# A change to a kernel

A Trainium2 kernel in raw Bass. Each change is traced through the code before it is run; then its result is given, and at the end why.

## The inputs

The reference program's inputs, by name, type and shape:

~~~text
x: float32 [3125, 128]
src: int32 [100000]
dst: int32 [100000]
edge_type_200: int32 [100000]
edge_weight1: float32 [100000, 1]
L0_gnn_V1: float32 [8, 128, 128]
L0_gnn_comp1: float32 [200, 8]
L0_gnn_loop1: float32 [128, 128]
L0_gnn_bias1: float32 [128]
L0_gnn_V2: float32 [8, 128, 128]
L0_gnn_comp2: float32 [200, 8]
L0_gnn_loop2: float32 [128, 128]
L0_gnn_bias2: float32 [128]
L1_gnn_W1: float32 [128, 128]
L1_gnn_b1: float32 [128]
L1_gnn_W2: float32 [128, 128]
L1_gnn_b2: float32 [128]
~~~

## The kernel

This version passes the check below. Parts that the changes do not touch are left out, as marked.

~~~python
from contextlib import ExitStack
import concourse.bass as bass
import numpy as np
from concourse import mybir
ALU = mybir.AluOpType
ACT = mybir.ActivationFunctionType
AX = mybir.AxisListType
F32, F16, BF16, I32 = mybir.dt.float32, mybir.dt.float16, mybir.dt.bfloat16, mybir.dt.int32
P = 128
N, D, E, R, NB = 3125, 128, 100000, 200, 8
GROUPS = -(-N // P)
LAST_ROWS = N - (GROUPS - 1) * P
TILES = 784
GATHERED = -(-E // P)
RAW = 7
XG = 5
LATE = 18
EARLY_BLOCKS = LATE - 1
EARLY_PER_GROUP = 4
EARLY_SLABS = 24
SLOTS = 5
FIRST_SLOTS = 3
CARRIED_SLABS, CARRIED_BLOCKS = 2, 20
PARTS_BIAS = SLOTS - 2
FIRST_TILES = 32
CHUNK = 8
SLOTS_RING = 8
RING = SLOTS_RING * CHUNK
CHUNKS = TILES // CHUNK
CPG = 4
NODES = P // CPG
SRC_BLOCKS = GROUPS
TW = 7
MAX_AT = NODES - 1
CN = MAX_AT + TW
MARGIN = CN + 2
ZW = MARGIN + P + CN + 1
KEYS = SRC_BLOCKS * TW
BANK_BLOCKS = (13, 12)
PE_ROW = CHUNK + 2
ET = 8
ET_CHUNKS = TILES // ET
RH = R // 2
PAD_DST = 4000
EPS = 1e-5
def after(eng, sem, value):
    if isinstance(value, int) and value <= 0:
        return
    eng.wait_ge(sem, value)
def begun_early(g):
    return not isinstance(g, int) or g < EARLY_SLABS
def is_group(g, number):
    return isinstance(g, int) and g == number
class Chain:
    def __init__(self, eng, sem, base=0):
        self.eng, self.sem, self.at, self.count = eng, sem, base, 0
    def link(self, ins):
        self.at, self.count = self.at + 1, self.count + 1
        ins.then_inc(self.sem, 1)
        self.eng.wait_ge(self.sem, self.at)
def semaphore(nc, t, ctx, name):
    if t.second_branch and t.numbers:
        return ctx.enter_context(nc.semaphore(name, num=t.numbers.pop()))
    made = ctx.enter_context(nc.semaphore(name))
    if t.first_branch:
        t.numbers.append(made.num)
    return made
def flat(ap):
    return ap.rearrange("p a b -> p (a b)")
def one(ap, g):
    if isinstance(g, int):
        return ap[:, g, :]
    return ap[:, bass.ds(g, 1), :].rearrange("p a b -> p (a b)")
def prepare(nc, io, t):
    x, src, dst, norm = io["x"], io["src"], io["dst"], io["edge_weight1"]
    with ExitStack() as ctx:
        sb = lambda n, s, d: ctx.enter_context(nc.sbuf_tensor("pre_" + n, s, d))
        sem = lambda n: ctx.enter_context(nc.semaphore("pre_" + n))
# ... lines 79 to 93 left out
        ps = lambda n: ctx.enter_context(nc.psum_tensor("pre_" + n, [P, 512], F32))
# ... lines 95 to 109 left out
        def edge_loads(eng, raw, flat_dram, done):
            eng.dma_start(raw[:, 0:RAW - 1, :], flat_dram[0:full].rearrange("(c q e) -> q c e", q=P, e=P)).then_inc(done, 16)
            eng.dma_start(raw[0:rows, RAW - 1, :], flat_dram[full:full + rows * P].rearrange("(q e) -> q e", e=P)).then_inc(done, 16)
            eng.dma_start(raw[rows:rows + 1, RAW - 1, 0:tail], flat_dram[full + rows * P:E].rearrange("(q e) -> q e", q=1)).then_inc(done, 16)
        @block.sync
        def _(sp):
# ... lines 116 to 133 left out
            for i, name in enumerate(("L0_gnn_bias1", "L0_gnn_bias2")):
                sp.dma_start(t.bias_row[i][:, :], io[name].rearrange("(a n) -> a n", a=1)).then_inc(w_in, 16)
            for i, name in enumerate(("L1_gnn_b1", "L1_gnn_b2")):
                sp.dma_start(t.bias_all[i][:, :], io[name].rearrange("(a n) -> a n", a=1).to_broadcast([P, D])).then_inc(w_in, 16)
# ... lines 138 to 143 left out
            def relu(c):
                act.wait_ge(scale_ready, c + 1)
                for g in range(c * XG, (c + 1) * XG):
                    ins = nc.scalar.activation(t.H[:, g, :], t.X[:, g, :], ACT.Relu, bias=shift[:, g:g + 1],
                                               scale=rstd[:, g:g + 1])
                ins.then_inc(h_ready, 1)
# ... lines 150 to 161 left out
        def _(pool):
# ... lines 163 to 167 left out
            g.memset(t.ident[:, :], 0.0).then_inc(consts_set, 1)
            g.memset(t.ones[:, :], 1.0).then_inc(consts_set, 1)
            g.memset(t.zero16[:, :], 0.0).then_inc(consts_set, 1)
            g.memset(t.ones16[:, :], 1.0).then_inc(consts_set, 1)
# ... lines 172 to 177 left out
            io_ = lambda out, pattern, base=0, cm=0: g.iota(out, pattern=pattern, base=base, channel_multiplier=cm,
                                                           allow_small_or_imprecise_dtypes=True).then_inc(consts_set, 1)
            io_(t.iota[:, :], [[1, KEYS]])
            io_(t.iota128[:, :], [[1, P]])
# ... lines 182 to 201 left out
            def turn(blocks, ps_pair, done):
                for c in range(RAW):
                    ins = m.transpose(ps_pair[c // 4][:, c % 4 * P:(c % 4 + 1) * P], blocks[:, c, :], t.ident[:, :])
                ins.then_inc(done, 1)
# ... lines 206 to 218 left out
        def _(dve):
            v = nc.vector
            k = Chain(dve, ve)
            def finish_scale(c):
                cols = slice(c * XG, (c + 1) * XG)
                dve.wait_ge(sd_ready, c + 1)
                k.link(v.reciprocal(rstd[:, cols], rstd[:, cols]))
                v.scalar_tensor_tensor(out=shift[:, cols], in0=mv[:, cols, 0], scalar=-1.0, in1=rstd[:, cols],
                                       op0=ALU.mult, op1=ALU.mult).then_inc(scale_ready, 1)
            for c in range(GROUPS // XG):
                groups = range(c * XG, (c + 1) * XG)
# ... lines 230 to 235 left out
                k.link(ins)
                v.tensor_scalar(rstd[:, c * XG:(c + 1) * XG], mv[:, c * XG:(c + 1) * XG, 1], EPS, None, ALU.add).then_inc(var_ready, 1)
                if c:
                    finish_scale(c - 1)
# ... lines 240 to 247 left out
            v.tensor_tensor(diag[0][:, :, :], t.ident[:, :].unsqueeze(1).to_broadcast(cols),
                            t_min[:, :].unsqueeze(2).to_broadcast(cols), ALU.mult).then_inc(low_ready, 1)
            dve.wait_ge(dst_t, 1)
            last = dst_f[:, RAW - 1, :]
            k.link(v.scalar_tensor_tensor(out=last, in0=last, scalar=float(PAD_DST - 1), in1=last, op0=ALU.is_lt, op1=ALU.mult))
            k.link(v.tensor_reduce(t_max[:, :], dst_f[:, :, :], AX.X, ALU.max))
            v.tensor_tensor(diag[1][:, :, :], t.ident[:, :].unsqueeze(1).to_broadcast(cols),
                            t_max[:, :].unsqueeze(2).to_broadcast(cols), ALU.mult).then_inc(high_ready, 1)
            k.link(v.tensor_single_scalar(ia[:, :], t.idx[:, :], 7, ALU.logical_shift_right))
            v.tensor_copy(fa[:, :], ia[:, :])
# ... lines 258 to 311 left out
class Coefficients:
    def __init__(self, nc, io, t, ctx, name):
        self.nc, self.io, self.t = nc, io, t
        sem = lambda n: semaphore(nc, t, ctx, f"{name}_{n}")
        self.etype = ctx.enter_context(nc.sbuf_tensor(f"{name}_types", [RH, 2, ET * P], I32))
        self.onehot = ctx.enter_context(nc.sbuf_tensor(f"{name}_onehot", [RH, 2, 2, ET * P], BF16))
        self.ps = ctx.enter_context(nc.psum_tensor(f"{name}_ps", [P, 512], F32))
        self.etype_in = [sem(f"types_in{s}") for s in range(4)]
        self.onehot_ready, self.product_done, self.coef_ready = sem("onehot_ready"), sem("product_done"), sem("coef_ready")
    def load(self, eng, m, s):
        after(eng, self.onehot_ready, m - 1)
        count = ET * P if not isinstance(m, int) else min(ET * P, E - m * ET * P)
        rows = self.io["edge_type_200"].rearrange("(a n) -> a n", a=1)
        eng.dma_start(self.etype[:, s % 2, 0:count], rows[:, bass.ds(m * ET * P, count)].to_broadcast([RH, count]))\
           .then_inc(self.etype_in[s], 16)
    def make_onehot(self, eng, m, quarter_m, s):
        after(eng, self.product_done, m - 1)
        eng.wait_ge(self.etype_in[s], (quarter_m + 1) * 16)
        for h in range(2):
            ins = self.nc.vector.tensor_scalar(self.onehot[:, s % 2, h, :], self.etype[:, s % 2, :], self.t.type_id[0:RH, h:h + 1],
                                               None, ALU.is_equal)
        ins.then_inc(self.onehot_ready, 1)
    def multiply(self, eng, m, s):
        after(eng, self.coef_ready, m)
        eng.wait_ge(self.onehot_ready, m + 1)
        for e in range(ET):
            for h in range(2):
                for part in range(3):
                    ins = self.nc.tensor.matmul(self.ps[:, e * 2 * NB:(e + 1) * 2 * NB], self.onehot[:, s, h, e * P:(e + 1) * P],
                                                self.t.comp[:, part, h, :], start=(h == 0 and part == 0),
                                                stop=(h == 1 and part == 2))
        ins.then_inc(self.product_done, 1)
    def scale(self, eng, m):
        eng.wait_ge(self.product_done, m + 1)
        for l in range(2):
            ins = self.nc.vector.tensor_tensor(self.t.coef[l][:, bass.ds(m * ET, ET), :],
                                               self.ps[:, 0:ET * 2 * NB].rearrange("p (e l b) -> p l e b", l=2, b=NB)[:, l, :, :],
                                               self.t.norm[:, bass.ds(m * ET, ET)].unsqueeze(2).to_broadcast([P, ET, NB]), ALU.mult)
        ins.then_inc(self.coef_ready, 1)
class Finish:
    def __init__(self, nc, t, ctx, name, layer, whole=True):
        self.nc, self.t, self.layer = nc, t, layer
        sb = lambda n, s, d: ctx.enter_context(nc.sbuf_tensor(f"{name}_{n}", s, d))
        sem = lambda n: semaphore(nc, t, ctx, f"{name}_{n}")
        self.sem_passed = sem("passed")
        self.ZT = sb("ZT", [P, NB, P], F32) if whole else None
        self.h_stage, self.hT = sb("h_stage", [P, P], F32), sb("hT", [P, P], F32)
        self.ps_h = ctx.enter_context(nc.psum_tensor(f"{name}_ps_h", [P, 512], F32))
        self.ps_o = ctx.enter_context(nc.psum_tensor(f"{name}_ps_o", [P, 512], F32))
        self.staged, self.turned, self.hT_ready = sem("staged"), sem("turned"), sem("hT_ready")
        self.out_done, self.h_new, self.rows_out = sem("out_done"), sem("h_new"), sem("rows_out")
        if layer == 1:
            self.xs, self.hn, self.r = sb("xs", [P, P], F32), sb("hn", [P, P], F32), sb("r", [P, P], F32)
            self.hp, self.parts, self.hnT = sb("hp", [P, P], F32), sb("parts", [P, 3, P], BF16), sb("hnT", [P, P], F32)
            self.stats, self.mv, self.roots = sb("stats", [P, 6], F32), sb("mv", [P, 2], F32), sb("roots", [P, 2], F32)
            self.xs_ready, self.xs_kept, self.var_ready, self.sd_ready = sem("xs_ready"), sem("xs_kept"), sem("var_ready"), sem("sd_ready")
            self.hn_ready, self.hn_turned, self.hnT_ready = sem("hn_ready"), sem("hn_turned"), sem("hnT_ready")
            self.w1_done, self.parts_ready, self.parts_kept = sem("w1_done"), sem("parts_ready"), sem("parts_kept")
            self.chain = sem("chain")
    def hold(self, act, sem, value):
        if isinstance(value, int) and value <= 0:
            return
        act.wait_ge(sem, value)
        act.sem_inc(self.sem_passed, 1)
    def act_stage(self, act, g):
        self.hold(act, self.turned, g)
        self.nc.scalar.activation(self.h_stage[:, :], one(self.t.H, g), ACT.Copy).then_inc(self.staged, 1)
    def act_hT(self, act, g):
        self.hold(act, self.out_done, g)
        self.hold(act, self.turned, g + 1)
        self.nc.scalar.activation(self.hT[:, :], self.ps_h[:, 0:P], ACT.Copy).then_inc(self.hT_ready, 1)
    def pe_turn(self, pe, g):
        after(pe, self.hT_ready, g)
        pe.wait_ge(self.staged, g + 1)
        self.nc.tensor.transpose(self.ps_h[:, 0:P], self.h_stage[:, :], self.t.ident[:, :]).then_inc(self.turned, 1)
    def pe_out(self, pe, g, ZT):
        t, m = self.t, self.nc.tensor
        after(pe, self.h_new if self.layer == 0 else self.parts_ready, g)
        pe.wait_ge(self.hT_ready, g + 1)
        for b in range(NB):
            m.matmul(self.ps_o[:, 0:P], ZT[:, b, :], t.V[self.layer][:, b, :], start=(b == 0), stop=False)
        m.matmul(self.ps_o[:, 0:P], self.hT[:, :], t.W[self.layer][:, :], start=False, stop=False)
        m.matmul(self.ps_o[:, 0:P], t.ones[0:1, :], t.bias_row[self.layer][:, :], start=False, stop=True)\
         .then_inc(self.out_done, 1)
    def pe_turn_new(self, pe, g):
        pe.wait_ge(self.hn_ready, g + 1)
        self.nc.tensor.transpose(self.ps_h[:, P:2 * P], self.hn[:, :], self.t.ident[:, :]).then_inc(self.hn_turned, 1)
    def pe_w1(self, pe, g):
        pe.wait_ge(self.hnT_ready, g + 1)
        self.nc.tensor.matmul(self.ps_o[:, P:2 * P], self.hnT[:, :], self.t.W[2][:, :], start=True, stop=True).then_inc(self.w1_done, 1)
    def act_relu(self, act, g, rows_dram):
        self.hold(act, self.out_done, g + 1)
        self.nc.scalar.activation(one(self.t.H, g), self.ps_o[:, 0:P], ACT.Relu).then_inc(self.h_new, 1)
        self.hold(act, self.h_new, g + 1)
        act.dma_start(rows_dram[bass.ds(g * P, P), :], one(self.t.H, g)).then_inc(self.rows_out, 16)
    def act_x(self, act, g):
        self.hold(act, self.xs_ready, g + 1)
        self.nc.scalar.activation(one(self.t.X, g), self.xs[:, :], ACT.Copy).then_inc(self.xs_kept, 1)
        self.hold(act, self.var_ready, g + 1)
        self.nc.scalar.activation(self.roots[:, :], self.roots[:, :], ACT.Sqrt).then_inc(self.sd_ready, 1)
    def act_hnT(self, act, g):
        self.hold(act, self.w1_done, g)
        self.hold(act, self.hn_turned, g + 1)
        self.nc.scalar.activation(self.hnT[:, :], self.ps_h[:, P:2 * P], ACT.Copy).then_inc(self.hnT_ready, 1)
    def act_parts(self, act, g, rows_dram=None):
        t, s = self.t, self.nc.scalar
        self.hold(act, self.parts_ready, g + 1)
        s.activation(one(t.HP[0], g), self.hp[:, :], ACT.Copy).then_inc(self.parts_kept, 1)
        out = t.S[0][:, bass.ds(g, 1), :, :].rearrange("p a b c -> p (a b) c")
        s.activation(out, self.parts[:, :, :], ACT.Copy).then_inc(self.parts_kept, 1)
        if rows_dram is not None:
            self.hold(act, self.parts_kept, 2 * (g + 1))
            act.dma_start(rows_dram[bass.ds(g * P, P), :], one(t.HP[0], g)).then_inc(self.rows_out, 16)
    def dve_x(self, dve, g):
        t, v = self.t, self.nc.vector
        self.k = Chain(dve, self.chain, 8 * g)
        after(dve, self.xs_kept, g)
        dve.wait_ge(self.out_done, g + 1)
        v.tensor_tensor(self.xs[:, :], self.ps_o[:, 0:P], one(t.X, g), ALU.add).then_inc(self.xs_ready, 1)
        dve.wait_ge(self.xs_ready, g + 1)
        self.k.link(v.bn_stats(self.stats[:, :], self.xs[:, :]))
        dve.sem_inc(self.sem_passed, 1)
        self.k.link(v.bn_aggr(self.mv[:, :], self.stats[:, :]))
        v.tensor_scalar(self.roots[:, 0:1], self.mv[:, 1:2], EPS, None, ALU.add)
        v.tensor_scalar(self.roots[:, 1:2], t.deg[:, bass.ds(g, 1)], 1.0, None, ALU.add).then_inc(self.var_ready, 1)
    def dve_norm(self, dve, g):
        t, v, k = self.t, self.nc.vector, self.k
        dve.wait_ge(self.sd_ready, g + 1)
        k.link(v.reciprocal(self.roots[:, :], self.roots[:, :]))
        v.tensor_scalar(t.dinv[:, bass.ds(g, 1)], self.roots[:, 1:2], 1.0, None, ALU.mult)
        k.link(v.tensor_scalar(self.r[:, :], self.xs[:, :], self.mv[:, 0:1], self.roots[:, 0:1], ALU.subtract, ALU.mult))
        v.tensor_scalar(self.hn[:, :], self.r[:, :], 0.0, None, ALU.max).then_inc(self.hn_ready, 1)
    def dve_parts(self, dve, g):
        t, v, k = self.t, self.nc.vector, Chain(dve, self.chain, 8 * g + 4)
        after(dve, self.parts_kept, 2 * g)
        dve.wait_ge(self.w1_done, g + 1)
        k.link(v.tensor_scalar(self.hp[:, :], self.ps_o[:, P:2 * P], self.roots[:, 1:2], None, ALU.mult))
        split(v, k, self.hp, self.r, self.parts, self.parts_ready)
        assert self.k.count == 4 and k.count == 4
def split(v, k, whole, r, parts, done):
    k.link(v.tensor_scalar(parts[:, 0, :], whole[:, :], 1.0, None, ALU.mult))
    k.link(v.tensor_tensor(r[:, :], whole[:, :], parts[:, 0, :], ALU.subtract))
    k.link(v.tensor_scalar(parts[:, 1, :], r[:, :], 1.0, None, ALU.mult))
    v.tensor_tensor(parts[:, 2, :], r[:, :], parts[:, 1, :], ALU.subtract).then_inc(done, 1)
def relational_layer(nc, io, t, layer, rows_in, rows_out):
    name = f"rel{layer}"
    with ExitStack() as ctx:
        sb = lambda n, s, d: ctx.enter_context(nc.sbuf_tensor(f"{name}_{n}", s, d))
        sem = lambda n: semaphore(nc, t, ctx, f"{name}_{n}")
        ps = lambda n: ctx.enter_context(nc.psum_tensor(f"{name}_{n}", [P, 512], F32))
        idx = [sb(f"idx{i}", [P, n * CHUNK], I32) for i, n in enumerate((2, 2, 4))]
        C = [sb(f"C{i}", [P, CHUNK, NB, TW], F32) for i in range(2)]
        ZT = [sb(f"ZT{i}", [P, NB, ZW], F32) for i in range(2)]
        fin = Finish(nc, t, ctx, name, layer, whole=False)
# ... lines 466 to 474 left out
        if layer == 0:
            M = [sb(f"M{i}", [P, CHUNK, KEYS], BF16) for i in range(2)]
            lo = [sb(f"lo{i}", [P, CHUNK, P], BF16) for i in range(2)]
            A = [sb(f"A{i}", [P, SRC_BLOCKS, ZW], F16) for i in range(2)]
# ... lines 479 to 481 left out
            co = Coefficients(nc, io, t, ctx, name)
        else:
            early_sum, ps_early = sb("early_sum", [P, P], F32), ps("ps_early")
            early_in = [sem(f"early_in{s}") for s in range(FIRST_SLOTS)]
            early_done, early_kept = sem("early_done"), sem("early_kept")
            early_summed = sem("early_summed")
        block = ctx.enter_context(nc.Block())
        AHEAD = 6
        def hold(eng, s, value):
            if isinstance(value, int) and value <= 0:
                return
            eng.wait_ge(s, value)
            eng.sem_inc(passed, 1)
        def groups(eng, body):
            for g in range(4):
                body(g, g % 2)
            end = LATE if layer else GROUPS - 3
            with eng.Fori(2, end // 2) as pair:
                for parity in range(2):
                    body(pair * 2 + parity, parity)
            for g in range(end, GROUPS):
                body(g, g % 2)
        def chunks_of(g):
            return CHUNKS - (GROUPS - 1) * CPG if is_group(g, GROUPS - 1) else CPG
        def makes(g, j):
            return layer == 0 and not (isinstance(g, int) and g * CPG + j + AHEAD >= ET_CHUNKS)
        def early_slab(g, j):
            if layer == 0 or not isinstance(g, int) or g < LATE:
                return None
            if g < GROUPS - 2:
                return (g - LATE) * EARLY_PER_GROUP + j
            return {(GROUPS - 2, 0): EARLY_SLABS - 4, (GROUPS - 2, 1): EARLY_SLABS - 3, (GROUPS - 1, 0): EARLY_SLABS - 2}.get((g, j))
        def bank(b, n):
            return b[:, 0:n * CN].rearrange("p (a n) -> p a n", n=CN)
        @block.gpsimd
        def _(pool):
            g_ = nc.gpsimd
            def stage(which, c):
                n = (2, 2, 4)[which] * CHUNK
                g_.tensor_copy(idx[which][:, :], t.idx[:, bass.ds(c * CHUNK, n)]).then_inc(idx_ready, 1)
            def chunk(m, s, is_end=False):
                c = m * SLOTS_RING + s
                hold(pool, edges_done, c - (SLOTS_RING - 1))
# ... lines 525 to 550 left out
        if layer == 0:
            @block.sync
            def _(sp):
                for m in range(AHEAD):
                    co.load(sp, m, m % 4)
                def store_slab(q, parity):
                    sp.dma_start(t.A_dram[bass.ds(q, 1), :, :].rearrange("a p (b n) -> (a p) b n", n=P),
                                 A[parity][:, :, MARGIN:MARGIN + P]).then_inc(a_out, 16)
                def group(g, parity):
                    for j in range(chunks_of(g)):
                        if makes(g, j):
                            co.load(sp, g * CPG + (j + AHEAD), (j + AHEAD) % 4)
                        if j == 1 and not is_group(g, 0):
                            sp.wait_ge(a_kept, g * CPG + 1)
                            store_slab(g - 1, 1 - parity)
# ... lines 566 to 569 left out
        else:
            @block.sync
            def _(sp):
                for n in range(EARLY_SLABS):
                    after(sp, early_done, n - (FIRST_SLOTS - 1))
                    sp.dma_start(flat(t.slots[n % FIRST_SLOTS][:, 0:EARLY_BLOCKS, :]), t.A_dram[n, :, 0:EARLY_BLOCKS * P]).then_inc(early_in[n % FIRST_SLOTS], 16)
                sp.wait_ge(early_done, EARLY_SLABS)
                for s in range(FIRST_SLOTS):
                    sp.dma_start(flat(t.slots[s][:, EARLY_BLOCKS:, :]), t.A_dram[s, :, EARLY_BLOCKS * P:]).then_inc(t.a_in[s], 16)
        @block.vector
        def _(dve):
# ... lines 581 to 588 left out
            def match_nodes(c, s):
                shape = [P, CHUNK, TW]
                v.tensor_tensor(match[s], t.rel[:, bass.ds(c * CHUNK, CHUNK)].unsqueeze(2).to_broadcast(shape),
                                nodes.unsqueeze(1).to_broadcast(shape), ALU.is_equal).then_inc(match_ready, 1)
            def build_lo(c, s):
                after(dve, m_free, c)
                shape = [P, CHUNK, P]
                v.tensor_tensor(lo[s][:, :, :], lows.unsqueeze(1).to_broadcast(shape),
                                t.src_lo[:, bass.ds(c * CHUNK, CHUNK)].unsqueeze(2).to_broadcast(shape), ALU.is_equal)
            def build_keys(c, s):
                shape = [P, CHUNK, KEYS]
                v.tensor_tensor(M[s][:, :, :], keys.unsqueeze(1).to_broadcast(shape),
                                t.key[:, bass.ds(c * CHUNK, CHUNK)].unsqueeze(2).to_broadcast(shape), ALU.is_equal).then_inc(m_ready, 1)
            def weigh(c, s):
                after(dve, edges_done, c - 1)
                if layer == 0:
                    dve.wait_ge(co.coef_ready, c + 1)
                dve.wait_ge(match_ready, c + 1)
                shape = [P, CHUNK, NB, TW]
                v.tensor_tensor(C[s][:, :, :, :], match[s].unsqueeze(2).to_broadcast(shape),
                                t.coef[layer][:, bass.ds(c * CHUNK, CHUNK), :].unsqueeze(3).to_broadcast(shape), ALU.mult).then_inc(c_ready, 1)
            def keep_early(g, n):
                dve.wait_ge(early_done, n + 1)
                v.tensor_reduce(early_sum[:, :], ps_early[:, 0:3 * P].rearrange("p (c n) -> p n c", c=3), AX.X, ALU.add)\
                 .then_inc(early_summed, 1)
                dve.wait_ge(fin.parts_kept, 2 * (g - 1))
                dve.wait_ge(early_summed, 2 * n + 1)
                v.tensor_tensor(early_sum[:, :], early_sum[:, :], t.HP[0][:, n, :], ALU.add).then_inc(early_summed, 1)
                dve.wait_ge(early_summed, 2 * n + 2)
                v.scalar_tensor_tensor(out=t.HP[1][:, n, :], in0=early_sum[:, :], scalar=t.dinv[:, n:n + 1],
                                       in1=t.bias_all[0][:, :], op0=ALU.mult, op1=ALU.add).then_inc(early_kept, 1)
            def keep_deg(q):
                dve.wait_ge(deg_done, q + 1)
                v.tensor_scalar(t.deg[:, bass.ds(q, 1)], fin.ps_h[:, 2 * P:2 * P + 1], 1.0, None, ALU.mult).then_inc(deg_kept, 1)
            def group(g, parity):
                is_first, is_last = is_group(g, 0), is_group(g, GROUPS - 1)
                for j in range(chunks_of(g)):
# ... lines 626 to 638 left out
                    if layer == 1 and j == 2 and not is_first:
                        fin.dve_x(dve, g - 1)
                        fin.dve_norm(dve, g - 1)
                    if layer == 1 and j == 0 and not (isinstance(g, int) and g < 2):
                        fin.dve_parts(dve, g - 2)
                    begun = early_slab(g, j - 1) if j else early_slab(g - 1, CPG - 1)
                    if begun is not None:
                        keep_early(g, begun)
            groups(dve, group)
            if layer == 0:
                keep_deg(GROUPS - 2)
                keep_deg(GROUPS - 1)
            else:
# ... lines 652 to 657 left out
        def _(pe):
# ... lines 659 to 663 left out
            def clear(b, cols):
                return m_.matmul(b[:, 0:cols], t.zero16[:, 0:P], t.zero16[:, 0:cols], start=True, stop=False)
            def early(n):
                pe.wait_ge(fin.parts_kept, 2 * EARLY_BLOCKS)
                pe.wait_ge(early_in[n % FIRST_SLOTS], (n // FIRST_SLOTS + 1) * 16)
                after(pe, early_kept, n)
                for b in range(EARLY_BLOCKS):
                    ins = m_.matmul(ps_early[:, 0:3 * P], t.slots[n % FIRST_SLOTS][:, b, :],
                                    t.S[0][:, b, :, :].rearrange("p c n -> p (c n)"), start=(b == 0), stop=(b == EARLY_BLOCKS - 1))
                ins.then_inc(early_done, 1)
# ... lines 674 to 693 left out
            def sum_edges(g, c, j, at):
                s, slot = j % 2, None
                n = CHUNK
                if isinstance(c, int) and c == CHUNKS - 1:
                    n = GATHERED - c * CHUNK
                pe.wait_ge((ring_even, ring_odd)[s], (g * (CPG // 2) + (j // 2 + 1)) * (16 * CHUNK) - 16 * (CHUNK - n))
                pe.wait_ge(c_ready, c + 1)
                return s, n
            def next_bank(c, s):
                after(pe, zt_kept, c)
                return clear(ps_z[1 - s], NB * CN)
            def out_and_deg(q, parity):
                pe.wait_ge(zt_kept, q * CPG + (CPG + 1) if not is_group(q, GROUPS - 1) else CHUNKS)
                fin.pe_out(pe, q, ZT[parity][:, :, MARGIN:MARGIN + P])
                if layer == 0:
                    pe.wait_ge(a_kept, q * CPG + (CPG + 1) if not is_group(q, GROUPS - 1) else CHUNKS)
                    after(pe, deg_kept, q)
                    for b in range(SRC_BLOCKS):
                        ins = m_.matmul(fin.ps_h[:, 2 * P:2 * P + 1], A[parity][:, b, MARGIN:MARGIN + P], t.ones16[:, 0:1],
                                        start=(b == 0), stop=(b == SRC_BLOCKS - 1))
                    ins.then_inc(deg_done, 1)
            def turn(g):
                if layer == 0:
                    after(pe, deg_kept, g)
                fin.pe_turn(pe, g)
            clear(ps_z[0], NB * CN)
            def group(g, parity):
                is_first, is_last = is_group(g, 0), is_group(g, GROUPS - 1)
                for j in range(chunks_of(g)):
# ... lines 723 to 737 left out
                    if not (isinstance(c, int) and c == CHUNKS - 1):
                        next_bank(c, s)
                        m_.matmul(bank(ps_z[1 - s], NB)[:, :, 0:1], ring[:, first + CHUNK - 1, :], C[s][:, CHUNK - 1, :, bass.ds(at[CHUNK], 1)],
                                  start=False, stop=False).then_inc(edges_done, 1)
                    if early_slab(g, j) is not None:
                        early(early_slab(g, j))
                    if layer == 1 and j == 2 and not is_first:
                        fin.pe_turn_new(pe, g - 1)
                    if layer == 1 and j == 3 and not is_first:
                        fin.pe_w1(pe, g - 1)
                    if j == 3 or (is_last and j == 0):
                        if is_last:
                            out_and_deg(g - 1, 1 - parity)
                            if layer == 1:
                                fin.pe_turn_new(pe, g - 1)
                                fin.pe_w1(pe, g - 1)
                        turn(g)
            groups(pe, group)
            out_and_deg(GROUPS - 1, (GROUPS - 1) % 2)
            if layer == 1:
                early(EARLY_SLABS - 1)
                fin.pe_turn_new(pe, GROUPS - 1)
                fin.pe_w1(pe, GROUPS - 1)
        @block.scalar
        def _(act):
            s_ = nc.scalar
            regs = [act.alloc_register(f"{name}_copy_at{i}") for i in range(2)]
            def spread(g, j, parity, at, ready, value, banks, targets, kept, guards):
                copies = [(parity, at[0])]
                if j == 0 and not is_group(g, 0):
# ... lines 768 to 779 left out
            def finish(q, rows):
                if layer == 0:
                    fin.act_relu(act, q, rows_out)
                else:
                    fin.act_x(act, q)
            def group(g, parity):
                is_first, is_last = is_group(g, 0), is_group(g, GROUPS - 1)
                for j in range(chunks_of(g)):
# ... lines 788 to 803 left out
                        if layer == 1 and not is_first:
                            fin.act_parts(act, g - 1)
                        fin.act_hT(act, g)
                    if is_last and j == 0:
                        fin.act_stage(act, g)
                        finish(g - 1, rows_out)
                        if layer == 1:
                            fin.act_hnT(act, g - 1)
                        fin.act_hT(act, g)
                        if layer == 1:
                            fin.act_parts(act, g - 1)
            groups(act, group)
            finish(GROUPS - 1, rows_out)
            if layer == 1:
                fin.act_hnT(act, GROUPS - 1)
                fin.act_parts(act, GROUPS - 1)
            if layer == 0:
                act.wait_ge(fin.rows_out, 16 * GROUPS)
def dense_layer(nc, t, layer, out):
    name = f"gcn{layer}"
    last = layer == 1
    with ExitStack() as ctx:
        sb = lambda n, s, d: ctx.enter_context(nc.sbuf_tensor(f"{name}_{n}", s, d))
        sem = lambda n: semaphore(nc, t, ctx, f"{name}_{n}")
        ps = lambda n: ctx.enter_context(nc.psum_tensor(f"{name}_{n}", [P, 512], F32))
        A = t.slots
# ... lines 830 to 837 left out
        def slots(eng, body):
            rounds = GROUPS // SLOTS
            for s in range(SLOTS):
                body(s, s, 0)
            with eng.Fori(1, rounds - 1) as m:
                for s in range(SLOTS):
                    body(m * SLOTS + s, s, m)
            for s in range(SLOTS):
                body((rounds - 1) * SLOTS + s, s, rounds - 1)
        @block.sync
        def _(sp):
            def load(g, s, m):
                if isinstance(m, int) and m == 0 and (last or s < FIRST_SLOTS):
                    return
                after(sp, agg_done, g - (SLOTS - 1))
                b0 = EARLY_BLOCKS if not last and begun_early(g) else 0
                sp.dma_start(A[s][:, b0:, :].rearrange("p b n -> p (b n)"),
                             t.A_dram[bass.ds(g, 1), :, b0 * P:].rearrange("a p n -> (a p) n")).then_inc(a_in[s], 16)
            slots(sp, load)
            for s in range(0 if last else SLOTS):
                sp.wait_ge(agg_done, GROUPS - SLOTS + s + 1)
                sp.dma_start(flat(A[s][:, :, :]), t.A_dram[s, :, :]).then_inc(a_in[s], 16)
        @block.tensor
        def _(pe):
            def group(g, s, m):
                pe.wait_ge(a_in[s], (m + (1 + ahead)) * 16)
                after(pe, tail.z_ready, g - (SLOTS - 1))
                carried = CARRIED_BLOCKS if last and isinstance(g, int) and g < CARRIED_SLABS else 0
                b0 = EARLY_BLOCKS if not last and begun_early(g) else carried
                for b in range(b0, SRC_BLOCKS):
                    ins = nc.tensor.matmul(ps_g[s][:, 0:3 * P], A[s][:, b, :], t.S[layer][:, b, :, :].rearrange("p c n -> p (c n)"),
                                           start=(b == b0 and not carried), stop=(b == SRC_BLOCKS - 1))
                ins.then_inc(agg_done, 1)
                if not last:
                    tail.pe_multiply(pe, g - 2)
                    tail.pe_turn(pe, g - 1, z[(s - 1) % SLOTS])
            slots(pe, group)
            if not last:
                def begin_next(s, b0, b1):
                    pe.wait_ge(a_in[s], (1 + GROUPS // SLOTS) * 16)
                    pe.wait_ge(tail.z_ready, GROUPS - SLOTS + s + 1)
                    pe.wait_ge(tail.parts_kept, CARRIED_BLOCKS + PARTS_BIAS)
                    for b in range(b0, b1):
                        nc.tensor.matmul(ps_g[s][:, 0:3 * P], A[s][:, b, :], t.S[1][:, b, :, :].rearrange("p c n -> p (c n)"),
                                         start=(b == 0), stop=False)
# ... lines 883 to 890 left out
            def group(g, s, m):
                if last:
                    tail.store(act, g, z[s], out, z_out[s])
                else:
                    tail.act(act, g, s)
# ... lines 896 to 905 left out
        def _(dve):
            v = nc.vector
            def group(g, s, m):
# ... lines 909 to 923 left out
                if begun_early(g):
                    tail.scale_add(v, g, z[s], one(t.HP[1], g)).then_inc(tail.z_ready, 1)
                else:
                    v.tensor_tensor(z[s][:, :], z[s][:, :], one(t.HP[0], g), ALU.add).then_inc(chain, 1)
                    dve.wait_ge(chain, g + 2)
                    tail.scale_add(v, g, z[s], t.bias_all[0][:, :]).then_inc(tail.z_ready, 1)
# ... lines 930 to 940 left out
class DenseTail:
    def __init__(self, nc, t, ctx, name, last):
        self.nc, self.t, self.last = nc, t, last
        sem = lambda n: semaphore(nc, t, ctx, f"{name}_{n}")
        self.z_ready, self.passed = sem("z_ready"), sem("waits_passed")
        self.layer = 1 if last else 0
        if not last:
            sb = lambda n, s, d: ctx.enter_context(nc.sbuf_tensor(f"{name}_{n}", s, d))
            ps = lambda n: ctx.enter_context(nc.psum_tensor(f"{name}_{n}", [P, 512], F32))
# ... lines 950 to 953 left out
            self.parts_ready, self.parts_kept, self.chain = sem("parts_ready"), sem("parts_kept"), sem("split_chain")
            self.hp_kept = sem("hp_kept")
    def scale_add(self, v, g, z, rest):
        return v.scalar_tensor_tensor(out=z[:, :], in0=z[:, :], scalar=self.t.dinv[:, bass.ds(g, 1)], in1=rest,
                                      op0=ALU.mult, op1=ALU.add)
    def combine(self, dve, v, k, g, z):
        t = self.t
        k.link(v.tensor_tensor(z[:, :], z[:, :], one(t.HP[self.layer], g), ALU.add))
        ins = self.scale_add(v, g, z, t.bias_all[self.layer][:, :])
        if self.last:
            k.link(ins)
            v.tensor_tensor(z[:, :], z[:, :], one(t.X, g), ALU.add).then_inc(self.z_ready, 1)
        else:
            ins.then_inc(self.z_ready, 1)
    def pe_turn(self, pe, g, z):
        if isinstance(g, int) and g < 0:
            return
        after(pe, self.zT_ready, g)
        pe.wait_ge(self.z_ready, g + 1)
        self.nc.tensor.transpose(self.ps_t[:, 0:P], z[:, :], self.t.ident[:, :]).then_inc(self.turned, 1)
    def hold(self, act, sem, value):
        if isinstance(value, int) and value <= 0:
            return
        act.wait_ge(sem, value)
        act.sem_inc(self.passed, 1)
    def store(self, act, g, z, out, done):
        rows = LAST_ROWS if isinstance(g, int) and g == GROUPS - 1 else P
        self.hold(act, self.z_ready, g + 1)
        act.dma_start(out[bass.ds(g * P, rows), :], z[0:rows, :]).then_inc(done, 16)
    def act(self, act, g, slot):
# ... lines 984 to 986 left out
        if exists(g - 2):
            hold(self.w_done, g - 1)
            s.activation(one(t.HP[1], g - 2), self.ps_o[:, 0:P], ACT.Copy, scale=t.dinv[:, bass.ds(g - 2, 1)]).then_inc(self.hp_kept, 1)
        if exists(g - 1):
            hold(self.w_done, g - 1)
            hold(self.turned, g)
            s.activation(self.zT[:, :], self.ps_t[:, 0:P], ACT.Relu).then_inc(self.zT_ready, 1)
        if exists(g - 4):
            hold(self.parts_ready, g - 3)
            out = t.S[1][:, bass.ds(g - 4, 1), :, :].rearrange("p a b c -> p (a b) c")
            s.activation(out, self.parts[(slot - 4) % SLOTS][:, :, :], ACT.Copy).then_inc(self.parts_kept, 1)
    def pe_multiply(self, pe, g):
        if isinstance(g, int) and g < 0:
            return
        pe.wait_ge(self.zT_ready, g + 1)
        after(pe, self.hp_kept, g)
        self.nc.tensor.matmul(self.ps_o[:, 0:P], self.zT[:, :], self.t.W[3][:, :], start=True, stop=True).then_inc(self.w_done, 1)
    def split_begin(self, dve, g, s):
        after(dve, self.parts_kept, g - (SLOTS - 1) + PARTS_BIAS)
        dve.wait_ge(self.hp_kept, g + 1)
        dve.sem_inc(self.passed, 1)
        self.nc.vector.tensor_scalar(self.parts[s][:, 0, :], one(self.t.HP[1], g), 1.0, None, ALU.mult).then_inc(self.chain, 1)
    def split_rest(self, dve, g, s):
        dve.wait_ge(self.chain, 3 * g + 1)
        dve.sem_inc(self.passed, 1)
        self.nc.vector.tensor_tensor(self.r[:, :], one(self.t.HP[1], g), self.parts[s][:, 0, :], ALU.subtract).then_inc(self.chain, 1)
    def split_second(self, dve, g, s):
        dve.wait_ge(self.chain, 3 * g + 2)
        self.nc.vector.tensor_scalar(self.parts[s][:, 1, :], self.r[:, :], 1.0, None, ALU.mult).then_inc(self.chain, 1)
    def split_third(self, dve, g, s):
        dve.wait_ge(self.chain, 3 * g + 3)
        self.nc.vector.tensor_tensor(self.parts[s][:, 2, :], self.r[:, :], self.parts[s][:, 1, :], ALU.subtract).then_inc(self.parts_ready, 1)
def any_order_coefficients(nc, io, t):
    with ExitStack() as ctx:
        co = Coefficients(nc, io, t, ctx, "any_coef")
        block = ctx.enter_context(nc.Block())
        def chunks(eng, step):
            for m in range(4):
                step(m, 0, m)
            with eng.Fori(1, ET_CHUNKS // 4) as four:
                for s in range(4):
                    step(four * 4 + s, four, s)
            for m in range(ET_CHUNKS // 4 * 4, ET_CHUNKS):
                step(m, m // 4, m % 4)
        @block.sync
        def _(sp):
            chunks(sp, lambda m, quarter_m, s: co.load(sp, m, s))
        @block.tensor
        def _(pe):
            chunks(pe, lambda m, quarter_m, s: co.multiply(pe, m, s % 2))
        @block.vector
        def _(dve):
            def step(m, quarter_m, s):
                co.make_onehot(dve, m, quarter_m, s)
                co.scale(dve, m)
            chunks(dve, step)
class AnyOrder:
    def __init__(self, nc, t, ctx, name, rows_in):
        self.nc, self.t, self.rows_in, self.name = nc, t, rows_in, name
        sb = lambda n, s, d: ctx.enter_context(nc.sbuf_tensor(f"{name}_{n}", s, d))
        sem = lambda n: semaphore(nc, t, ctx, f"{name}_{n}")
        self.idx, self.rows = sb("idx", [P, 1], I32), sb("rows", [P, D], F32)
        self.match = sb("match", [P, P], F32)
        self.idx_ready, self.landed, self.done, self.passed = sem("idx_ready"), sem("landed"), sem("done"), sem("pool_waits_passed")
        self.match_ready, self.factor_ready, self.sum_ready = sem("match_ready"), sem("factor_ready"), sem("sum_ready")
        self.cleared, self.dve_passed = sem("cleared"), sem("dve_waits_passed")
# ... lines 1053 to 1066 left out
    def wait_rows(self, pe, tile, n):
        pe.wait_ge(self.idx_ready, n + 1)
        pe.wait_ge(self.landed, (tile + 1) * 16)
    def one_hot(self, dve, g, tile, n):
        dve.wait_ge(self.done, n + 1)
        self.nc.vector.tensor_scalar(self.match[:, :], self.t.iota128[:, :], self.t.group_lo[:, bass.ds(g, 1)],
                                     self.t.dst[:, bass.ds(tile, 1)], ALU.add, ALU.is_equal).then_inc(self.match_ready, 1)
        dve.wait_ge(self.match_ready, n + 1)
def any_order_relational(nc, t, layer, rows_in, rows_out):
    name = f"any_rel{layer}"
    with ExitStack() as ctx:
        ps = lambda n: ctx.enter_context(nc.psum_tensor(f"{name}_{n}", [P, 512], F32))
        C = ctx.enter_context(nc.sbuf_tensor(f"{name}_C", [P, NB, P], F32))
        fin = Finish(nc, t, ctx, name, layer)
# ... lines 1081 to 1084 left out
        HB = NB // 2
        @block.gpsimd
        def _(pool):
            way.gather(pool)
# ... lines 1089 to 1111 left out
        def _(act):
            with act.Fori(0, GROUPS) as g:
                nc.scalar.activation(fin.h_stage[:, :], one(t.H, g), ACT.Copy).then_inc(fin.staged, 1)
                fin.hold(act, fin.turned, g + 1)
                nc.scalar.activation(fin.hT[:, :], fin.ps_h[:, 0:P], ACT.Copy).then_inc(fin.hT_ready, 1)
                if layer == 0:
                    fin.act_relu(act, g, rows_out)
                else:
                    fin.act_x(act, g)
                    fin.act_hnT(act, g)
                    fin.act_parts(act, g, rows_out)
            act.wait_ge(fin.rows_out, 16 * GROUPS)
# ... lines 1124 to 1154 left out
def any_order_gcn(nc, t, layer, rows_in, rows_out, out):
    name = f"any_gcn{layer}"
    last = layer == 1
    with ExitStack() as ctx:
        z = ctx.enter_context(nc.sbuf_tensor(f"{name}_z", [P, P], F32))
        ps_g = ctx.enter_context(nc.psum_tensor(f"{name}_ps_g", [P, 512], F32))
        tail = DenseTail(nc, t, ctx, name, last)
        way = AnyOrder(nc, t, ctx, name, rows_in)
        chain, stored = semaphore(nc, t, ctx, f"{name}_chain"), semaphore(nc, t, ctx, f"{name}_stored")
        block = ctx.enter_context(nc.Block())
        def groups(eng, body):
            with eng.Fori(0, GROUPS - 1) as g:
                body(g)
            body(GROUPS - 1)
        @block.gpsimd
        def _(pool):
            way.gather(pool)
# ... lines 1172 to 1174 left out
            def group(g):
                with pe.Fori(0, TILES) as tile:
                    n = tile + g * TILES
                    way.wait_rows(pe, tile, n)
                    pe.wait_ge(way.match_ready, n + 1)
                    nc.tensor.matmul(ps_g[:, 0:P], way.match[:, :], way.rows[:, :], start=True, stop=True).then_inc(way.done, 1)
                if not last:
                    pe.wait_ge(tail.z_ready, g + 1)
                    nc.tensor.transpose(tail.ps_t[:, 0:P], z[:, :], t.ident[:, :]).then_inc(tail.turned, 1)
                    pe.wait_ge(tail.zT_ready, g + 1)
                    nc.tensor.matmul(tail.ps_o[:, 0:P], tail.zT[:, :], t.W[3][:, :], start=True, stop=True).then_inc(tail.w_done, 1)
# ... lines 1186 to 1188 left out
            def group(g):
                if last:
                    tail.store(act, g, z, out, stored)
                else:
                    tail.hold(act, tail.turned, g + 1)
                    nc.scalar.activation(tail.zT[:, :], tail.ps_t[:, 0:P], ACT.Relu).then_inc(tail.zT_ready, 1)
                    tail.hold(act, tail.parts_ready, g + 1)
                    nc.scalar.activation(one(t.HP[1], g), tail.hp[:, :], ACT.Copy).then_inc(tail.parts_kept, 1)
                    tail.hold(act, tail.parts_kept, g + 1)
                    act.dma_start(rows_out[bass.ds(g * P, P), :], one(t.HP[1], g)).then_inc(stored, 16)
# ... lines 1199 to 1224 left out
def program(nc, io, out, force_slow=False):
    t = Tensors()
    t.numbers, t.first_branch, t.second_branch = [], False, False
    with ExitStack() as ctx:
        sb = lambda n, s, d: ctx.enter_context(nc.sbuf_tensor(n, s, d))
        dram = lambda n, s, d: nc.dram_tensor(n, s, d, kind="Internal").ap()
        t.h1_dram, t.h2_dram = dram("h1_rows", (GROUPS * P, D), F32), dram("h2_rows", (GROUPS * P, D), F32)
        t.A_dram = dram("A_slabs", (GROUPS, P, SRC_BLOCKS * P), F16)
        t.X, t.H = sb("X", [P, GROUPS, D], F32), sb("H", [P, GROUPS, D], F32)
        t.V = [sb(f"V{i}", [P, NB, D], F32) for i in range(2)]
        t.W = [sb(f"W{i}", [P, D], F32) for i in range(4)]
        t.bias_row = [sb(f"bias_row{i}", [1, D], F32) for i in range(2)]
        t.bias_all = [sb(f"bias_all{i}", [P, D], F32) for i in range(2)]
        t.ident, t.ones, t.ones16 = sb("ident", [P, P], F32), sb("ones", [P, P], F32), sb("ones16", [P, 2], F16)
# ... lines 1239 to 1250 left out
        t.first_in = [ctx.enter_context(nc.semaphore(n)) for n in ("ring_even", "ring_odd")]
# ... lines 1252 to 1254 left out
        right = lambda c, n, s, d: c.enter_context(nc.sbuf_tensor(n, s, d, side="right"))
        left = lambda c, n, s, d: c.enter_context(nc.sbuf_tensor(n, s, d))
        t.HP, t.S = [None, None], [None, None]
        t.first_branch = True
        with nc.If(slow == 0):
            with ExitStack() as parts:
                t.a_in = [semaphore(nc, t, parts, f"slab_in{s}") for s in range(SLOTS)]
                t.ps_c = parts.enter_context(nc.psum_tensor("dve_bank", [P, 512], F32))
# ... lines 1263 to 1273 left out
                t.ps_g = [parts.enter_context(nc.psum_tensor(f"ps_g{s}", [P, 512], F32)) for s in range(SLOTS)]
# ... lines 1275 to 1287 left out
_INS = ["x", "src", "dst", "edge_type_200", "edge_weight1", "L0_gnn_V1", "L0_gnn_comp1", "L0_gnn_loop1", "L0_gnn_bias1",
        "L0_gnn_V2", "L0_gnn_comp2", "L0_gnn_loop2", "L0_gnn_bias2", "L1_gnn_W1", "L1_gnn_b1", "L1_gnn_W2", "L1_gnn_b2"]
def kernel(**inputs):
# ... lines 1291 to 1296 left out
    for name in _INS:
        a = _np.ascontiguousarray(inputs[name])
        arrays[f"in_{name}_dram"] = a
        io[name] = nc.dram_tensor(f"in_{name}_dram", a.shape, _mybir.dt.from_np(a.dtype), kind="ExternalInput").ap()
    out = nc.dram_tensor("out_0_dram", (N, D), _mybir.dt.float32, kind="ExternalOutput").ap()
# ... lines 1302 to 1305 left out
~~~

## The check

Each version is built for the chip and then run in the instruction-level simulator with its race detector on. The run must end, and the outputs must be finite and agree with the reference within bounds. A version can fail by a data race, a semaphore race, a deadlock, NaN or inf, wrong values, a read of memory that it has not written, or a refusal by the build. The simulator fills memory that was never written with NaN and refuses most reads of bytes that still belong to an earlier tile.

## Change 1, to the kernel above

~~~diff
--- before.py
+++ after.py
@@ -358,6 +358,7 @@
         self.h_stage, self.hT = sb("h_stage", [P, P], F32), sb("hT", [P, P], F32)
         self.ps_h = ctx.enter_context(nc.psum_tensor(f"{name}_ps_h", [P, 512], F32))
         self.ps_o = ctx.enter_context(nc.psum_tensor(f"{name}_ps_o", [P, 512], F32))
+        self.ps_last = self.ps_o
         self.staged, self.turned, self.hT_ready = sem("staged"), sem("turned"), sem("hT_ready")
         self.out_done, self.h_new, self.rows_out = sem("out_done"), sem("h_new"), sem("rows_out")
         if layer == 1:
@@ -368,6 +369,8 @@
             self.hn_ready, self.hn_turned, self.hnT_ready = sem("hn_ready"), sem("hn_turned"), sem("hnT_ready")
             self.w1_done, self.parts_ready, self.parts_kept = sem("w1_done"), sem("parts_ready"), sem("parts_kept")
             self.chain = sem("chain")
+    def bank(self, g):
+        return self.ps_last if is_group(g, GROUPS - 1) else self.ps_o
     def hold(self, act, sem, value):
         if isinstance(value, int) and value <= 0:
             return
@@ -386,22 +389,23 @@
         self.nc.tensor.transpose(self.ps_h[:, 0:P], self.h_stage[:, :], self.t.ident[:, :]).then_inc(self.turned, 1)
     def pe_out(self, pe, g, ZT):
         t, m = self.t, self.nc.tensor
-        after(pe, self.h_new if self.layer == 0 else self.parts_ready, g)
+        if self.bank(g) is self.ps_o:
+            after(pe, self.h_new if self.layer == 0 else self.parts_ready, g)
         pe.wait_ge(self.hT_ready, g + 1)
         for b in range(NB):
-            m.matmul(self.ps_o[:, 0:P], ZT[:, b, :], t.V[self.layer][:, b, :], start=(b == 0), stop=False)
-        m.matmul(self.ps_o[:, 0:P], self.hT[:, :], t.W[self.layer][:, :], start=False, stop=False)
-        m.matmul(self.ps_o[:, 0:P], t.ones[0:1, :], t.bias_row[self.layer][:, :], start=False, stop=True)\
+            m.matmul(self.bank(g)[:, 0:P], ZT[:, b, :], t.V[self.layer][:, b, :], start=(b == 0), stop=False)
+        m.matmul(self.bank(g)[:, 0:P], self.hT[:, :], t.W[self.layer][:, :], start=False, stop=False)
+        m.matmul(self.bank(g)[:, 0:P], t.ones[0:1, :], t.bias_row[self.layer][:, :], start=False, stop=True)\
          .then_inc(self.out_done, 1)
     def pe_turn_new(self, pe, g):
         pe.wait_ge(self.hn_ready, g + 1)
         self.nc.tensor.transpose(self.ps_h[:, P:2 * P], self.hn[:, :], self.t.ident[:, :]).then_inc(self.hn_turned, 1)
     def pe_w1(self, pe, g):
         pe.wait_ge(self.hnT_ready, g + 1)
-        self.nc.tensor.matmul(self.ps_o[:, P:2 * P], self.hnT[:, :], self.t.W[2][:, :], start=True, stop=True).then_inc(self.w1_done, 1)
+        self.nc.tensor.matmul(self.bank(g)[:, P:2 * P], self.hnT[:, :], self.t.W[2][:, :], start=True, stop=True).then_inc(self.w1_done, 1)
     def act_relu(self, act, g, rows_dram):
         self.hold(act, self.out_done, g + 1)
-        self.nc.scalar.activation(one(self.t.H, g), self.ps_o[:, 0:P], ACT.Relu).then_inc(self.h_new, 1)
+        self.nc.scalar.activation(one(self.t.H, g), self.bank(g)[:, 0:P], ACT.Relu).then_inc(self.h_new, 1)
         self.hold(act, self.h_new, g + 1)
         act.dma_start(rows_dram[bass.ds(g * P, P), :], one(self.t.H, g)).then_inc(self.rows_out, 16)
     def act_x(self, act, g):
@@ -427,7 +431,7 @@
         self.k = Chain(dve, self.chain, 8 * g)
         after(dve, self.xs_kept, g)
         dve.wait_ge(self.out_done, g + 1)
-        v.tensor_tensor(self.xs[:, :], self.ps_o[:, 0:P], one(t.X, g), ALU.add).then_inc(self.xs_ready, 1)
+        v.tensor_tensor(self.xs[:, :], self.bank(g)[:, 0:P], one(t.X, g), ALU.add).then_inc(self.xs_ready, 1)
         dve.wait_ge(self.xs_ready, g + 1)
         self.k.link(v.bn_stats(self.stats[:, :], self.xs[:, :]))
         dve.sem_inc(self.sem_passed, 1)
@@ -445,7 +449,7 @@
         t, v, k = self.t, self.nc.vector, Chain(dve, self.chain, 8 * g + 4)
         after(dve, self.parts_kept, 2 * g)
         dve.wait_ge(self.w1_done, g + 1)
-        k.link(v.tensor_scalar(self.hp[:, :], self.ps_o[:, P:2 * P], self.roots[:, 1:2], None, ALU.mult))
+        k.link(v.tensor_scalar(self.hp[:, :], self.bank(g)[:, P:2 * P], self.roots[:, 1:2], None, ALU.mult))
         split(v, k, self.hp, self.r, self.parts, self.parts_ready)
         assert self.k.count == 4 and k.count == 4
 def split(v, k, whole, r, parts, done):
@@ -485,6 +489,7 @@
             early_in = [sem(f"early_in{s}") for s in range(FIRST_SLOTS)]
             early_done, early_kept = sem("early_done"), sem("early_kept")
             early_summed = sem("early_summed")
+            fin.ps_last = ps("ps_last")
         block = ctx.enter_context(nc.Block())
         AHEAD = 6
         def hold(eng, s, value):
@@ -510,7 +515,7 @@
                 return None
             if g < GROUPS - 2:
                 return (g - LATE) * EARLY_PER_GROUP + j
-            return {(GROUPS - 2, 0): EARLY_SLABS - 4, (GROUPS - 2, 1): EARLY_SLABS - 3, (GROUPS - 1, 0): EARLY_SLABS - 2}.get((g, j))
+            return {(GROUPS - 2, 0): EARLY_SLABS - 4, (GROUPS - 2, 1): EARLY_SLABS - 3, (GROUPS - 2, 2): EARLY_SLABS - 2}.get((g, j))
         def bank(b, n):
             return b[:, 0:n * CN].rearrange("p (a n) -> p a n", n=CN)
         @block.gpsimd
@@ -642,6 +647,10 @@
                     if layer == 1 and j == 0 and not (isinstance(g, int) and g < 2):
                         fin.dve_parts(dve, g - 2)
                     begun = early_slab(g, j - 1) if j else early_slab(g - 1, CPG - 1)
+                    if begun == EARLY_SLABS - 2:
+                        begun = None
+                    if is_last and layer == 1 and j == 1:
+                        begun = EARLY_SLABS - 2
                     if begun is not None:
                         keep_early(g, begun)
             groups(dve, group)
@@ -745,13 +754,13 @@
                         fin.pe_turn_new(pe, g - 1)
                     if layer == 1 and j == 3 and not is_first:
                         fin.pe_w1(pe, g - 1)
+                    if is_last and j == 0:
+                        out_and_deg(g - 1, 1 - parity)
                     if j == 3 or (is_last and j == 0):
-                        if is_last:
-                            out_and_deg(g - 1, 1 - parity)
-                            if layer == 1:
-                                fin.pe_turn_new(pe, g - 1)
-                                fin.pe_w1(pe, g - 1)
                         turn(g)
+                    if layer == 1 and is_last and j == 1:
+                        fin.pe_turn_new(pe, g - 1)
+                        fin.pe_w1(pe, g - 1)
             groups(pe, group)
             out_and_deg(GROUPS - 1, (GROUPS - 1) % 2)
             if layer == 1:
@@ -807,11 +816,10 @@
                     if is_last and j == 0:
                         fin.act_stage(act, g)
                         finish(g - 1, rows_out)
-                        if layer == 1:
-                            fin.act_hnT(act, g - 1)
                         fin.act_hT(act, g)
-                        if layer == 1:
-                            fin.act_parts(act, g - 1)
+                    if is_last and j == 1 and layer == 1:
+                        fin.act_hnT(act, g - 1)
+                        fin.act_parts(act, g - 1)
             groups(act, group)
             finish(GROUPS - 1, rows_out)
             if layer == 1:
~~~

### Trace

1. The hunks, in order.
   - `Finish.__init__` gains the alias `self.ps_last = self.ps_o`.
   - A new `bank(g)` returns `ps_last` only for integer g = 24, otherwise `ps_o`.
   - `pe_out`, `pe_w1`, `act_relu`, `dve_x` and `dve_parts` address `bank(g)`. `pe_out` waits on `h_new` or `parts_ready` only when the bank is `ps_o`.
   - Layer 1 allocates the PSUM bank `ps_last`.
   - `early_slab` moves slab 22 from (24, 0) to (23, 2).
   - DVE suppresses `keep_early` for slab 22 at its natural place and does it at g = 24, j = 1.
   - PE, last group: `out_and_deg(23)` and `turn(24)` stay at j = 0. `pe_turn_new(23)` and `pe_w1(23)` go to the end of j = 1.
   - ACT, last group: `act_hnT(23)` and `act_parts(23)` go to j = 1. `act_stage(24)`, `act_x(23)` and `act_hT(24)` stay at j = 0.

2. Constants. GROUPS = 25, CHUNKS = 784/8 = 98, and `chunks_of(24)` = 98 - 96 = 2, so the last group has j = 0 and 1 (chunks 96 and 97). Both moved blocks therefore run exactly once.

3. Does `ps_last` fit? Printed for layer 1 are `dve_bank`, `ps_h`, `ps_o`, `ps_early`, `ps_last` and the `ps_z` pair, which makes 7 of 8 banks. Each is [P, 512] F32, one 2 KiB bank. The `ps_z` declaration and the place where `ps_g` opens relative to the layers are partly left out, so the total rests on the printed names. Nothing printed exceeds eight.

4. Layer 0 and the slow path. There `ps_last` is `ps_o`, so `self.bank(g) is self.ps_o` holds and the wait stays. In the any-order loop g is symbolic, and `is_group` gives False. For layer 0 the last group on PE is still `out_and_deg(23)`, then `turn(24)`. The generated order is unchanged.

5. The dropped wait at g = 24 in layer 1. `parts_ready >= 24` kept `pe_out(24)` from writing the `ps_o` bank while `dve_parts(23)` reads `ps_o[:, P:2P]`.
   - `pe_out(24)` now writes `ps_last[:, 0:P]`, with `start=(b == 0)` on its first matmul. No earlier printed writer or reader of that bank exists.
   - Its other inputs are `hT`, covered by `hT_ready >= 25`, and ZT[0], covered by `zt_kept >= 98`.
   - `dve_x(24)` reads `ps_last` after `out_done >= 25`. `pe_w1(24)` writes `ps_last[:, P:2P]` after `hnT_ready >= 25`, which descends from `dve_norm(24)`, later than the read. `dve_parts(24)` reads after `w1_done >= 25`.

   The new bank is ordered.

6. Slab 22 on PE. At (23, 2), `early(22)` waits `parts_kept >= 34`, `early_in[1] >= (22 // 3 + 1) * 16 = 128` and `early_kept >= 22`.
   - The slab load waits `early_done >= 20`, which `early(19)` at (22, 3) gives.
   - `early_kept` 22 comes from `keep_early(23, 21)`, done by DVE at j = 2 because `early_slab(23, 1)` = 21. Could DVE be stuck there behind PE? It first does `dve_x(22)` and `dve_norm(22)`, needing `out_done >= 23`; that call's place is in left-out lines.
   - Group 22 has the same shape: `early(18)` at (22, 2) waits for slab 17's keep, also at DVE j = 2. The new placement adds no new kind of dependency.

7. Slab 22 on DVE. At g = 23, j = 3, `begun` is 22 and becomes None. At g = 24, j = 1, `early_slab(24, 0)` is now None, and `begun` is set to 22.
   - `keep_early(24, 22)` waits `early_done >= 23`, `early_summed >= 45`, `parts_kept >= 46` and `early_summed >= 46`. The third is `act_parts(22)`, which wrote `HP[0][:, 22, :]`.
   - `early(23)` waits `early_kept >= 23` at the end of PE, so `ps_early` is not overwritten early.

   Counts agree.

8. Can the moved blocks deadlock?
   - PE: chunk 96, `out_and_deg(23)`, `turn(24)`, chunk 97, `pe_turn_new(23)`, `pe_w1(23)`.
   - ACT: `act_stage(24)`, `act_x(23)`, `act_hT(24)`, its j = 1 copies, `act_hnT(23)`, `act_parts(23)`.
   - `act_hT(24)` needs `out_done >= 24` and `turned >= 25`, both given at PE j = 0.
   - `pe_w1(23)` needs `hnT_ready >= 24`, which ACT gives after `hn_turned >= 24`.

   No cycle shows, though DVE's calls for group 23 are in left-out lines.

9. The bank `ps_h` in the new order. Its two halves have these accesses:
   - `pe_turn(24)` writes `self.ps_h[:, 0:P]` and increments `turned` to 25.
   - `act_hT(24)` reads `self.ps_h[:, 0:P]` after that and increments `hT_ready` to 25.
   - `pe_turn_new(23)` writes `self.ps_h[:, P:2 * P]`; its only wait is `pe.wait_ge(self.hn_ready, g + 1)`, i.e. 24.

   Before the change, `pe_turn_new(23)` came before `turn(24)`, and `turn(24)` came after `pe_w1(23)` with its `hnT_ready` wait. So the bank had one user at a time. Now the write of the upper half follows `turn(24)`. Is it ordered behind ACT's read of the lower half?

10. Following `hn_ready` 24 back: `dve_norm(23)` waits `sd_ready >= 24`, incremented by the Sqrt in `act_x(23)`. ACT issues that Sqrt before `act_hT(24)`, so `hn_ready` = 24 says nothing about the later read.
    - PE at j = 1 also waits on `c_ready >= 98` and the ring. `weigh(97)` behind `c_ready` waits on `edges_done` and `match_ready`, neither an ACT increment of this kind.
    - `next_bank` is skipped for chunk 97, so no `zt_kept` wait comes from there.
    - `keep_early(24, 22)` on DVE waits `parts_kept >= 46`, which is `act_parts(22)`, earlier than `act_hT(24)`.
    - The first PE wait that covers the read is `hnT_ready >= 24` in `pe_w1(23)` (`act_hnT(23)` follows `act_hT(24)` on ACT's FIFO). It comes after the transpose.

    Nothing printed orders the two. The partly unseen PE chunk lines show no `hT_ready` wait, and no outcome rests on them.

11. Do disjoint columns help? "The Trainium skill", page "PSUM — Partial Sum Buffer", says that a TensorE write and a ScalarE read of one bank and quadrant at once collide even at disjoint columns. Both accesses here span all 128 partitions of the `ps_h` bank. The kernel's other uses respect this: `turn` in layer 0 waits `deg_kept` before writing columns 0:P, although DVE reads column 2P. In ordinary groups, `pe_out(g)` waits `hT_ready >= g + 1` before the next `pe_turn_new(g)`.

12. Remaining buffers. `hT` is overwritten by `act_hT(24)` after `out_done >= 24`. `hnT(24)` waits `w1_done >= 24`. `xs` waits `xs_kept >= 24`. The DVE tail that rewrites `hn` is left out; `dve_parts(23)` waits `w1_done >= 24`, which covers the transpose's read if it comes first, as the shared `r` and `roots` suggest.

13. Weighing. The separate bank, the slab move and the counts hold. The one exposed place is `pe_turn_new(23)` writing the `ps_h` bank with no order against `act_hT(24)` reading it. On a typical timeline DVE's normalisation may keep them apart, so a check by actual overlap or by exact bytes could miss it. A detector that works by ordering per bank should report it. The forecast is a data race on the PSUM bank `ps_h` in the last group of layer 1.

Verdict before the run: it fails with a data race (chance of passing: 36 in 100).

### Result

The version failed with a data race.

~~~text
PsumBankConflict: PSUM bank conflict (core 0): PE WRITE(rel1_ps_h) and the earlier Activation READ(rel1_ps_h) both use PSUM bank 1, partitions 0-31, and nothing orders them: the earlier instruction is Activation instruction #887 and engine PE is only synchronized with Activation instructions through #886.
Prior Instruction I-17680 : ACT Activation out=[dt.float32@rel1_hT_set:[[128, 128], [1, 128]]] in=[dt.float32@rel1_ps_h_set:[[512, 128], [1, 128]], 0, 1, 0] func=ActivationFunctionType.Copy  update:S[rel1_hT_ready]++1
Current Instruction I-16428 :  PE Matmult wait:S[rel1_hn_ready]>=24 out=[dt.float32@rel1_ps_h_set+128:[[512, 128], [1, 128]]] in=[dt.float32@ident_set:[[128, 128], [1, 128]], dt.float32@rel1_hn_set:[[128, 128], [1, 128]]] start_tensor_calc=True stop_tensor_calc=True is_transpose=True tile_size=(128, 128) tile_position=(0, 0)  update:S[rel1_hn_turned]++1
~~~

## Trying a fix

Steps 9 and 10 found this fault. PE's write is `pe_turn_new(23)`, waiting `rel1_hn_ready>=24`; Activation #887 is `act_hT(24)`, reading `rel1_ps_h`, while PE is synchronized through #886. The moved transpose has to wait for `hT_ready` 25.

~~~diff
--- before.py
+++ after.py
@@ -760,4 +760,5 @@
                         turn(g)
                     if layer == 1 and is_last and j == 1:
+                        pe.wait_ge(fin.hT_ready, g + 1)
                         fin.pe_turn_new(pe, g - 1)
                         fin.pe_w1(pe, g - 1)
~~~

With g = 24 the wait counts 25, which `act_hT(24)` gives after reading `ps_h`. That read needs `out_done` 24 and `turned` 25, both issued on PE at j = 0, and follows `act_x(23)`, which `hn_ready` 24 already needs, so no cycle arises. The separate bank and slab 22 keep their places. The remaining risk is a later fault in the left-out DVE tail, where dropping `parts_ready` removed an indirect order; the printed chains seem to cover it. Chance of passing: 85 in 100.

The patched version passed the check.

The run confirms that, with `pe.wait_ge(fin.hT_ready, g + 1)` before the moved transpose, the check finds no further fault, also in the left-out DVE tail that the forecast doubted; the patched version was not run on a chip. The patch cures the fault. It gives up only the overlap of `pe_turn_new(23)` with `act_hT(24)`; the separate bank and the moved slab 22 stay. The printed code shows no other place to mend.

## Why change 1 failed

The deciding rule is order per PSUM bank. It comes from the message and from the skill page on PSUM: a TensorE write and a ScalarE read in one bank and quadrant collide even at disjoint columns. Before the change, the `hnT_ready` wait in `pe_w1(23)` and the place of `turn(24)` after it kept `ps_h` to one user at a time. A chip can be harmed when the two overlap, with error 1004 and wrong data in the reader. How often they overlap is not run.

The trace in hindsight. Steps 9 to 11 decided it.

Step 6 is false in "that call's place is in left-out lines" if it means `dve_x(22)`, the call that it names: `fin.dve_x(dve, g - 1)` is printed under `j == 2 and not is_first`.

Step 7 is false in the order of the waits, and so in "The third is `act_parts(22)`": in `keep_early` the `parts_kept` wait for 46 is second, before the wait for `early_summed` 45. Its counts hold.

The patched version settles the doubts of steps 3, 6, 8 and 12 for the simulator: the banks fit, no wait closes a cycle, and the check finds no race on the buffers of step 12. Steps 3, 8, 10 and 12 rested partly on left-out lines.

To carry over. When a PE write is moved past another user of its PSUM bank, check that every access by another engine to the same bank and quadrant, even at other columns, is ordered before or after the write. Either a wait on PE at or before the write descends from the completion of that access, or the access waits for the completion of the write. A semaphore that descends from the ACT instruction just before the read does not cover it.
